# A change to a kernel

A Trainium2 kernel in raw Bass. Each change is traced through the code before it is run; then its result is given, and at the end why.

## The inputs

From the reference program:

~~~python
kernel_name = 'mk_metaformer_d2_conv_nchw128_r2_4f5443'
~~~

The reference program's inputs, by name, type and shape:

~~~text
x: float32 [16, 64, 36, 100]
L0_conv_w_d: float32 [64, 64, 1, 9]
L0_conv_w_u: float32 [64, 64, 1, 9]
L0_conv_w_r: float32 [64, 64, 9, 1]
L0_conv_w_l: float32 [64, 64, 9, 1]
L0_ffn_gate_w: float32 [32, 64]
L0_ffn_gate_b: float32 [32]
L0_ffn_weight1: float32 [32, 65, 256]
L0_ffn_weight2: float32 [32, 257, 64]
L1_conv_w_d: float32 [64, 64, 1, 9]
L1_conv_w_u: float32 [64, 64, 1, 9]
L1_conv_w_r: float32 [64, 64, 9, 1]
L1_conv_w_l: float32 [64, 64, 9, 1]
L1_ffn_W: float32 [64, 64]
L1_ffn_V: float32 [64, 64]
L1_ffn_gamma: float32 [64]
L1_ffn_beta: float32 [64]
~~~

## The kernel

This version passes the check below. Parts that the changes do not touch are left out, as marked.

~~~python
import concourse.bass as bass
from concourse import mybir
from contextlib import ExitStack
B, C, H, W = 16, 64, 36, 100
HB = B // 2
S = H * W
HP, WP = H // 2, W // 2
SLOT = S // 2
HALF = (HB + 1) * SLOT
KT = 9
OFFS = (0, -2, -1, 1, 2)
NO = len(OFFS)
CH_ROWS = 4
CH = CH_ROWS * W
NCH = H // CH_ROWS
RING = 3
LANDED = 2 * 16
E, D1, HID, D2, TOPK = 32, C + 1, 256, 257, 8
NG = 4
TC = 120
NTC = S // TC
EDGE = 2
SPLIT_TAPS = 2 * 2 * NO * 128
SPLIT_LINES = 4 * HB * (WP + 2 * EDGE)
SEG = 30
BODY = 4
EPS_C, EPS_T, EPS_BN = 1e-6, 1e-5, 1e-5
GONE = -3e38
def metaformer(nc, x, conv_w, gate_w, gate_b, weight1, weight2, rnn_w, rnn_v, gamma, beta, out, t_dram, x1_dram, x2_dram):
    fp32, fp32r = mybir.dt.float32, mybir.dt.float32r
    ALU = mybir.AluOpType
    ACT = mybir.ActivationFunctionType
    ds = bass.ds
    with ExitStack() as ctx:
        def sb(name, shape):
            return ctx.enter_context(nc.sbuf_tensor(name, shape, fp32))
        def sem(name):
            return ctx.enter_context(nc.semaphore(name))
        img = sb("img", [128, 2 * HALF])
        with nc.sbuf_tensor("split", [128, SPLIT_TAPS + SPLIT_LINES], fp32r) as split:
            pass
        xl = sb("xl", [128, 2 * S])
        ring = sb("ring", [128, RING * CH])
        sq = sb("sq", [128, 2 * CH])
        sums = sb("sums", [128, RING * CH])
        rparts = ctx.enter_context(nc.sbuf_tensor("rparts", [128, 2 * CH], fp32r))
        rstd = sb("rstd", [128, CH])
        pick = sb("pick", [128, 254])
        spread = ctx.enter_context(nc.sbuf_tensor("spread", [128, 5 * 128], fp32r))
# ... lines 50 to 74 left out
        PS = [ctx.enter_context(nc.psum_tensor(f"ps{i}", [128, 512], fp32)) for i in range(8)]
        def half(buf, h):
            return buf[h * 64:(h + 1) * 64]
        wraw = xl[:, 0:2 * C * KT]
        wt = xl[0:64, 2 * C * KT:2 * C * KT + 2 * KT * 128].rearrange("p (a k s o) -> p a k s o", a=2, k=KT, s=2)
        hidden = xl[:, S + 1024:S + 2048]
        outt = xl[0:64, S + 2048:S + 2560]
        yb = xl[0:65, 0:BODY * SEG * B].rearrange("p (s t b) -> p s b t", s=BODY, b=B)
        x2b = xl[0:64, 1920:3840].rearrange("p (b t) -> p b t", b=B)
        ob = xl[0:64, 3840:5760].rearrange("p (b t) -> p b t", b=B)
        wsc = [xl[:, 5760 + h * 64:5824 + h * 64] for h in range(2)]
        wrow = xl[0:64, 5888:5952]
        taps_part = [split[:, p * 2 * NO * 128:(p + 1) * 2 * NO * 128] for p in range(2)]
        def split_line(h, part):
            n = HB * (WP + 2 * EDGE)
            a = SPLIT_TAPS + (2 * h + part) * n
            return split[:, a:a + n].rearrange("p (b j) -> p b j", b=HB)
        def line_pairs(h, part, d=0):
            return split_line(h, part)[:, :, EDGE + d:EDGE + d + WP]
        slots = img[:, :].rearrange("p (z b t) -> p z b t", z=2, b=HB + 1)
        lh = slots[:, 0, 1, 0:2 * NG * 128]
        def w1_at(e):
            if e < 28:
                return slots[0:D1, 0, 1 + 2 * (e // 7), (e % 7) * HID:(e % 7 + 1) * HID]
            b, a = (3, e - 28) if e < 31 else (5, 0)
            return slots[0:D1, 1, b, 16 * C + a * HID:16 * C + (a + 1) * HID]
        def w2_at(c, e):
            return slots[:, 1, 1 + 2 * (2 * c + e // 16), (e % 16) * C:(e % 16 + 1) * C]
        def b2_at(e, n=1):
            if e % 16 < 12:
                b, a = (7, 1)[e // 16], 16 * C + (e % 16) * C
            else:
                b, a = 5, 16 * C + HID + (e // 16) * 4 * C + (e % 16 - 12) * C
            return slots[0:1, 1, b, a:a + n * C]
# ... lines 109 to 131 left out
        ln = [Norm(i) for i in range(4)]
        state = [[sem(f"state{l}_{h}") for h in range(2)] for l in range(2)]
        hi = [[sem(f"hi{l}_{h}") for h in range(2)] for l in range(2)]
        lo = [[sem(f"lo{l}_{h}") for h in range(2)] for l in range(2)]
        taps_hi, taps_lo = ([sem(f"{n}{l}") for l in range(2)] for n in ("taps_hi", "taps_lo"))
        conv = [[sem(f"conv{l}_{h}") for h in range(2)] for l in range(2)]
        relaid = [[sem(f"relaid{l}_{h}") for h in range(2)] for l in range(2)]
        top_max, top_found, exp_done, replaced, inverse, kept_top, prob_ready = (
            sem(n) for n in ("top_max", "top_found", "exp_done", "replaced", "inverse", "kept_top", "prob_ready"))
        prob_saved = sem("prob_saved")
        transposed, pool_mm, pool_kept, pool_tr, pool_read = (
            sem(n) for n in ("transposed", "pool_mm", "pool_kept", "pool_tr", "pool_read"))
        tt_ready = [sem(f"tt_ready{j}") for j in range(2)]
        ew_dma, hid_mm, hid_act, eo_mm, outt_ready, lh_zero, lh_tr, lh_ready, lhg_ready = (
# ... lines 146 to 153 left out
        SPREAD = (PS[4], PS[7])
        STEPS = [H - 1, H - 2, W - 1, W - 2]
        LINES0 = [1, H, 2 * H - 1, 2 * H + W - 2]
        STEPS0 = [0, H - 1, 2 * H - 3, 2 * H + W - 4]
        LINES = 2 * H + 2 * W - 4
        assert LINES == LINES0[3] + STEPS[3]
        def nat(t):
            v = t if len(t.shape) == 3 else t.rearrange("b c h w -> b c (h w)")
            return v.rearrange("(h b) c t -> h c b t", h=2)
        def nat_all(t):
            return t.rearrange("b c t -> c b t")
        def rows_view(p, h):
            return img[p[0]:p[1], h * HALF:(h + 1) * HALF].rearrange("p (b r j) -> p b r j", r=H, j=WP)
        def cols_view(p, h):
            return img[p[0]:p[1], h * HALF:(h + 1) * HALF].rearrange("p (b r j) -> p b r j", r=W, j=HP)
        LOW, HIGH, ALL = (0, 64), (64, 128), (0, 128)
        SIDE = (LOW, HIGH)
        def shape_of(k):
            rows = k < 2
            view, n, pairs = (rows_view, H, WP) if rows else (cols_view, W, HP)
            if k % 2 == 0:
                return view, int(rows), (lambda s: s), (lambda s: s + 1), pairs
            return view, int(rows), (lambda s: s * -1 + (n - 1)), (lambda s: s * -1 + (n - 2)), pairs
        def each_step(eng, k, step):
            n, first = STEPS[k], sum(STEPS[:k])
            with eng.Fori(0, n // 2) as j:
                for u in range(2):
                    step(j * 2 + u, [PS[2 * ((first + u) % 2) + h] for h in range(2)])
            if n % 2:
                step(n - 1, [PS[2 * (first % 2) + h] for h in range(2)])
        SRC = [nat(x), nat(x), nat(t_dram), nat(x1_dram)]
        DST = [None, nat(t_dram), nat(x1_dram), nat(x2_dram)]
        EPS = [EPS_C, EPS_T, EPS_C, EPS_T]
        N2 = 2 * NCH
        def index(u, k):
            g, d, v = u
            return g * N2 + (d * N2 + v * NCH + k)
        def ring_use(u, k):
            g, d, v = u
            return g * (N2 // RING) + (d * N2 + v * NCH + k) // RING
        def units_before(u):
            g, d, v = u
            return g * 2 + (2 * d + v)
        def batch(i, u):
            g, d, v = u
            return g * 2 + (2 * d + v) if i != 2 else g * -2 + (HB - 1 - 2 * d - v)
        SCALE = NCH + 5
        PIECES = 2
        def behind(n, lag, units):
            k, j = n - lag, 0
            while k < 0:
                k, j = k + NCH, j + 1
            return units[j], k, (units + (None,))[j + 1]
        def pipeline(eng, i, phase, ending=None):
            if i == 1:
                with eng.Fori(0, NG) as g:
# ... lines 210 to 223 left out
        def stat_rows(v, k):
            return 2 * v + k % 2, 2 * (k // 2)
        def token_pieces(k):
            a, b = k * CH, (k + 1) * CH
            if b <= SLOT:
                return [(0, 0, a, CH)]
            if a >= SLOT:
                return [(0, 1, a - SLOT, CH)]
            return [(0, 0, a, SLOT - a), (SLOT - a, 1, 0, b - SLOT)]
        def slot_tokens(z, b, a, m):
            return slots[:, z, ds(b, 1), a:a + m].rearrange("p b t -> p (b t)")
        def whole(b):
            return slots[:, :, ds(b, 1), :].rearrange("p z b t -> p z (b t)")
        spare = slots[:, :, HB, :]
        def own(eng):
            eng.sem_inc(passed, 1)
        NIT = S // (BODY * SEG)
        HIT = NIT // 2
        block = ctx.enter_context(nc.Block())
        def sp_norm(sp, i, meanwhile=None):
            st = ln[i]
            def turn(g, final=False):
# ... lines 246 to 248 left out
                def chunk(t, n, h):
                    v, k = n // NCH, n % NCH
                    return t[h, :, ds(at[v], 1), k * CH:(k + 1) * CH].rearrange("c b t -> c (b t)")
                for n in range(N2):
# ... lines 253 to 256 left out
                    else:
                        sp.wait_ge(st.summed, g * N2 + (n + 1))
                        for h in range(2):
                            sp.dma_start(chunk(DST[i], n, h), half(sums, h)[:, r * CH:(r + 1) * CH]).then_inc(st.stored[r], 16)
                    if not final or n + RING < N2:
                        for h in range(2):
                            sp.dma_start(half(ring, h)[:, r * CH:(r + 1) * CH], chunk(SRC[i], n + RING, h)
                                         ).then_inc(st.loaded[r], 16)
            for r in range(RING):
                for h in range(2):
                    sp.dma_start(half(ring, h)[:, r * CH:(r + 1) * CH],
                                 SRC[i][h, :, batch(i, (0, 0, 0)), r * CH:(r + 1) * CH]).then_inc(st.loaded[r], 16)
            with sp.Fori(0, NG - 1) as g:
                turn(g)
# ... lines 271 to 276 left out
        def load_w1(sp, e0, n):
            slot = slots[0:D1, 0, 1 + 2 * (e0 // 7), 0:n * HID] if e0 < 28 else slots[0:D1, 1, 3 if n > 1 else 5, 16 * C:16 * C + n * HID]
            sp.dma_start(slot.rearrange("p (e h) -> p e h", e=n),
                         weight1[e0:e0 + n].rearrange("e d h -> d e h")).then_inc(ew_dma, 16)
        def load_b2(sp, e0, n):
            sp.dma_start(b2_at(e0, n).rearrange("p (e o) -> p e o", e=n),
                         weight2[e0:e0 + n, HID:D2, :].rearrange("e p o -> p e o")).then_inc(ew_dma, 16)
        def load_w2(sp, part):
            c, e0 = part // 2, 16 * (part % 2)
            sp.dma_start(slots[:, 1, 1 + 2 * part, 0:16 * C].rearrange("p (e o) -> p e o", e=16),
                         weight2[e0:e0 + 16, c * 128:(c + 1) * 128, :].rearrange("e p o -> p e o")).then_inc(ew_dma, 16)
# ... lines 288 to 300 left out
        def sp_taps(sp, l):
            for q in range(4):
                sp.dma_start(half(wraw, q % 2)[:, (q // 2) * C * KT:(q // 2 + 1) * C * KT],
                             conv_w[4 * l + q].rearrange("o i a b -> o (i a b)")).then_inc(wdma[l], 16)
        @block.sync
        def _(sp):
# ... lines 307 to 321 left out
            with sp.Fori(0, NIT) as i:
                sp.dma_start(x2b, nat_all(x2_dram)[:, :, ds(i * (BODY * SEG), BODY * SEG)]).then_inc(x2_in, 16)
                sp.wait_ge(added, i * BODY + 2 * BODY)
                sp.dma_start(nat_all(out.rearrange("b c h w -> b c (h w)"))[:, :, ds(i * (BODY * SEG), BODY * SEG)],
# ... lines 326 to 328 left out
        def _(pool):
            done = [0]
            def alone(ins):
                done[0] += 1
                ins.then_inc(pool_done, 1)
                pool.wait_ge(pool_done, done[0])
            for buf, value in ((ident, 0.0), (average, 0.0), (fold, 0.0), (gate, 0.0), (wbd, 0.0), (taps, 0.0), (ones, 1.0),
                               (pooled, 1.0)):
# ... lines 337 to 368 left out
            with pool.Fori(0, NG - 1) as g:
                pool.wait_ge(ln[2].summed, g * N2 + N2)
                own(pool)
                pool.tensor_copy(lhg[:, :], lh[:, ds(g * -256 + (NG - 2) * 256, 256)]).then_inc(lhg_ready, 1)
        def pe_taps(pe, l):
            pe.wait_ge(wdma[l], 64)
            wk = wraw.rearrange("p (a i k) -> p a k i", a=2, k=KT)
            for a in range(2):
                for k in range(KT):
                    if a == 1 and k % 4 == 0:
                        pe.wait_ge(wcp[l], k // 4 + 1)
                    last = pe.transpose(PS[4 + k // 4][0:64, (k % 4) * 128:(k % 4 + 1) * 128], wk[:, a, k, :], ident[:, :])
                    if k % 4 == 3 or k == KT - 1:
                        last.then_inc(wtr[l], 1)
        def pe_norm(pe, i, before=None, after=None, ending=None):
            st = ln[i]
            source = sums if DST[i] is not None else ring
            def phase(units):
                for n in range(NCH):
                    u, k, prev = behind(n, 0, units)
                    if u:
                        r = k % RING
                        if before:
                            for m in ((0, 1) if k == 0 else (k + 1,)):
                                if m < NCH:
                                    before(u, m)
                        if i == 0:
                            pe.wait_ge(st.loaded[r], (ring_use(u, k) + 1) * LANDED)
                        else:
                            pe.wait_ge(st.summed, index(u, k + 1))
                        if k >= RING or prev:
                            pe.wait_ge(st.kept, index(u, k - RING + 1))
                        pe.matmul(PS[r][:, 0:CH], centre[:, :], source[:, r * CH:(r + 1) * CH], start=True, stop=True
                                  ).then_inc(st.centred, 1)
                    u, k, prev = behind(n, SCALE, units)
                    if u:
                        q, p = stat_rows(u[2], k)
                        if i == 0 and k == 0 and not (prev or units[0][1]):
                            pe.wait_ge(spread_ready, 1)
                        if k == 0:
                            pe.wait_ge(st.rstd, units_before(u) * PIECES + PIECES)
                        if k >= 2 or prev:
                            pe.wait_ge(st.normed, index(u, k - 1))
                        for part in range(2):
                            last = pe.matmul(SPREAD[(u[2] * NCH + k) % 2][:, 0:CH], spread[32 * q:32 * q + 32, p * 64:p * 64 + 128],
                                             rparts[32 * q:32 * q + 32, part * CH:(part + 1) * CH],
                                             start=(part == 0), stop=(part == 1))
                        last.then_inc(st.spread, 1)
                    u, k, prev = behind(n, 2, units)
                    if u:
                        q, p = stat_rows(u[2], k)
                        c0 = 126 - 32 * (q % 2) - p
                        j = (u[2] * NCH + k) % 2
                        pe.wait_ge(st.squared, index(u, k + 1))
                        pe.matmul(PS[3][u[2] * 64:(u[2] + 1) * 64, 0:CH], pick[:, c0:c0 + 64], sq[:, j * CH:(j + 1) * CH],
                                  start=(k == 0), stop=(k == NCH - 1)).then_inc(st.var, 1)
                    u, k, prev = behind(n, SCALE + 2, units)
                    if u and after:
                        after(u, k, prev)
            pipeline(pe, i, phase, ending)
        def pe_rows(pe, l, k):
            def step(s, banks):
                for h in range(2):
                    acc = banks[h][:, 0:HB * WP].rearrange("p (b j) -> p b j", b=HB)
                    def products(tap_part, line_part):
                        for d in OFFS:
                            t0 = (k * NO + d + 2) * 128
                            ins = pe.matmul(acc, taps_part[tap_part][:, t0:t0 + 128], line_pairs(h, line_part, d),
                                            start=(tap_part == line_part == 0 and d == OFFS[0]),
                                            stop=(line_part == 1 and d == OFFS[-1]))
                        return ins
                    pe.wait_ge(hi[l][h], s + LINES0[k])
                    products(0, 0)
                    products(1, 0)
                    pe.wait_ge(lo[l][h], s + LINES0[k])
                    products(0, 1).then_inc(conv[l][h], 1)
            each_step(pe, k, step)
        def pe_columns(pe, l, k):
            view, s0, src, _, pairs = shape_of(k)
            with pe.Fori(0, STEPS[k]) as s:
                at = pe.snap(src(s))
                for h in range(2):
                    acc = PS[h][:, 0:HB * pairs].rearrange("p (b j) -> p b j", b=HB)
                    v = view(ALL, h)
                    pe.wait_ge(state[l][h], s + LINES0[k])
                    for n, d in enumerate(OFFS):
                        lo, hi = max(0, -d), min(pairs, pairs - d)
                        last = pe.matmul(acc[:, :, lo:hi], taps[:, (k * NO + d + 2) * 128:(k * NO + d + 3) * 128],
                                         v[:, s0:s0 + HB, ds(at, 1), lo + d:hi + d].rearrange("p b r j -> p b (r j)"),
                                         start=(n == 0), stop=(n == NO - 1))
                    last.then_inc(conv[l][h], 1)
        def pe_layer(pe, l):
            pe.wait_ge(taps_lo[l], 1)
            pe_rows(pe, l, 0)
            pe_rows(pe, l, 1)
            pe_columns(pe, l, 2)
            pe_columns(pe, l, 3)
        def logits(pe, u, k, prev):
            g, _, v = u
            if v == 0:
                return
            if k >= 2:
                pe.wait_ge(ln[1].taken, g * NCH + (k - 1))
            pe.wait_ge(ln[1].normed, index(u, k + 1))
            for v in range(2):
                last = pe.matmul(PS[5 + k % 2][:, 0:CH], gate[:, v * 128:(v + 1) * 128],
                                 xl[:, v * S + k * CH:v * S + (k + 1) * CH], start=(v == 0), stop=(v == 1))
            last.then_inc(ln[1].mixed, 1)
# ... lines 477 to 502 left out
        def mixture(pe, u, k):
            g, d, v = u
            n = v * NCH + k
            if n == 0:
                pe.wait_ge(lhg_ready, g + (d + 1))
            if n >= 2:
                pe.wait_ge(ln[2].summed, index(u, k - 1))
            for o, z, a, m in token_pieces(k):
                last = pe.matmul(PS[5 + n % 2][:, o:o + m], lhg[:, (1 - v) * 128:(2 - v) * 128],
                                 slot_tokens(z, g * -2 + (HB - 2 - 2 * d), a, m), start=True, stop=True)
            last.then_inc(ln[2].mixed, 1)
        def rnn_input(pe, u, k, prev):
            n = u[2] * NCH + k
            if k >= 2 or prev:
                pe.wait_ge(ln[3].taken, index(u, k - 1))
            pe.wait_ge(ln[3].normed, index(u, k + 1))
            for o, z, a, m in token_pieces(k):
                last = pe.matmul(PS[5 + n % 2][:, o:o + m], wbd[:, :], slot_tokens(z, batch(3, u), a, m), start=True, stop=True)
            last.then_inc(ln[3].mixed, 1)
        def fill_input(pe, bank, h, z, t0, s, c0, w, first):
            acc = PS[bank][0:64, 0:SEG * B].rearrange("p (t b) -> p b t", b=B)
            images = img[:, :].rearrange("p (z n) -> p z n", z=2)[:, ds(z, 1), s * SEG:s * SEG + HB * SLOT]
            tok = images.rearrange("p z (b t) -> p (z b) t", b=HB)[:, :, ds(t0 + c0, w)]
            pe.matmul(acc[:, h * HB:(h + 1) * HB, c0:c0 + w], wsc[h], tok, start=first, stop=True, skip_group_check=True)
        @block.tensor
        def _(pe):
# ... lines 529 to 601 left out
            pe.wait_ge(step_y, BODY * SEG)
            pe.sem_inc(seg_done, 1)
        def split_taps(act, l):
            act.wait_ge(taps_ready[l], 1)
            act.wait_ge(ln[2 * l].normed, NG * N2)
            act.activation(taps_part[0], taps[:, 0:2 * NO * 128], ACT.Copy).then_inc(taps_hi[l], 1)
        def act_relayout(act, l):
            relayout(act, l, 1, lambda o, a: act.activation(o, a, ACT.Copy))
        def relayout(eng, l, h, move):
            eng.wait_ge(state[l][h], LINES0[2] - 1)
            eng.wait_ge(lo[l][h], LINES0[2] - 1)
            eng.sem_inc(relaid[l][h], 1)
            with eng.Fori(0, HB) as b:
                eng.wait_ge(relaid[l][h], b + 1)
                own(eng)
                for hp in range(2):
                    for wp in range(2):
                        dst = cols_view(SIDE[hp], h)[:, ds(b, 1), wp::2, :].rearrange("p b w j -> p (b w) j")
                        src = rows_view(SIDE[wp], h)[:, ds(b + 1, 1), hp::2, :].rearrange("p b r j -> p j (b r)")
                        last = move(dst, src)
                last.then_inc(relaid[l][h], 1)
            eng.wait_ge(relaid[l][h], HB + 1)
            eng.sem_inc(state[l][h], 1)
        def act_norm(act, i, copy=False, ending=None):
            st = ln[i]
            def natural(u, k):
                r = k % RING
                if k >= RING or u[1] or u[2]:
                    act.wait_ge(st.stored[r], ring_use(u, k) * LANDED)
                    own(act)
                for h in range(2):
                    for hp in range(2):
                        dst = half(sums, h)[:, r * CH:(r + 1) * CH].rearrange("p (r w) -> p r w", w=W)[:, hp::2, :]
                        src = cols_view(SIDE[hp], h)[:, ds(batch(i, u), 1), :, k * (CH_ROWS // 2):(k + 1) * (CH_ROWS // 2)]
                        last = act.activation(dst, src.rearrange("p b w j -> p j (b w)"), ACT.Copy)
                last.then_inc(st.copied, 1)
            def phase(units):
                for n in range(NCH):
                    u, k, prev = behind(n, 0, units)
                    if u and copy:
                        natural(u, k)
                    u, k, prev = behind(n, 1, units)
                    if u:
                        j = (u[2] * NCH + k) % 2
                        act.wait_ge(st.centred, index(u, k + 1))
                        if k >= 2 or prev:
                            act.wait_ge(st.var, index(u, k - 1))
                        act.activation(sq[:, j * CH:(j + 1) * CH], PS[k % RING][:, 0:CH], ACT.Square).then_inc(st.squared, 1)
                        act.activation(xl[:, u[2] * S + k * CH:u[2] * S + (k + 1) * CH], PS[k % RING][:, 0:CH], ACT.Copy
                                       ).then_inc(st.kept, 1)
                    u, k, prev = behind(n, 3, units)
                    if u and k == NCH - 1:
                        act.wait_ge(st.var, index(u, NCH))
                        act.activation(half(rstd, u[2]), half(PS[3], u[2])[:, 0:CH], ACT.Sqrt, bias=half(eps, u[2])[:, i:i + 1]
                                       ).then_inc(st.std, 1)
            pipeline(act, i, phase, ending)
        def take_logits(act, g, k):
            act.wait_ge(ln[1].mixed, g * NCH + (k + 1))
            for o, z, a, m in token_pieces(k):
                last = act.activation(spare[:, z, a:a + m], PS[5 + k % 2][:, o:o + m], ACT.Identity, bias=gbias[:, 0:1])
            last.then_inc(ln[1].taken, 1)
        def route(act, g):
            for k in range(NCH):
                take_logits(act, g, k)
            act.activation(warm[:, :], ones[0:1, 0:1], ACT.Exp)
            act.wait_ge(top_found, g + 1)
            own(act)
            act.activation(whole(2 * g), spare, ACT.Exp, bias=stat[:, 0:1], accum_out=stat[:, 1:2]).then_inc(exp_done, 1)
            sums_stored(act, g)
            for c in range(1, NTC, 2):
                take_transposed(act, g, c, lambda o, a: act.activation(o, a, ACT.Copy))
            act.wait_ge(pool_mm, g * NTC + NTC)
            act.activation(tt_pool, PS[0][:, 0:128], ACT.Copy).then_inc(pool_kept, 1)
            act.wait_ge(pool_tr, g + 1)
            for v in range(2):
                for h in range(2):
                    last = act.activation(pooled[0:C, ds(g * 128 + (2 * v + h) * E, E)],
                                          half(PS[1], h)[:, v * 64 + h * E:v * 64 + (h + 1) * E], ACT.Copy)
            last.then_inc(pool_read, 1)
            act.wait_ge(prob_saved, g + 1)
            own(act)
        def sums_stored(eng, g):
            for r in range(RING):
                eng.wait_ge(ln[1].stored[r], g * (LANDED * N2 // RING) + LANDED * N2 // RING)
            own(eng)
        def take_transposed(eng, g, c, move):
            eng.wait_ge(transposed, g * NTC + (c + 1))
            if c >= RING:
                eng.wait_ge(pool_mm, g * NTC + (c - RING + 1))
            move(tt[:, (c % RING) * 384:(c % RING + 1) * 384], PS[5 + c % RING][0:TC, 0:384]).then_inc(tt_ready[c % 2], 1)
        @block.scalar
        def _(act):
            act.wait_ge(setup_dma, 80)
            act.wait_ge(consts, 1)
            act.wait_ge(taps_ready[0], 1)
            act_norm(act, 0)
            split_taps(act, 0)
            act_relayout(act, 0)
            for h in range(2):
                act.wait_ge(state[0][h], LINES)
            act_norm(act, 1, copy=True, ending=lambda g: route(act, g))
            for j in range(2):
                act.wait_ge(hid_mm, j + 1)
                act.activation(hidden[:, j * 512:(j + 1) * 512], PS[j][:, :], ACT.Gelu).then_inc(hid_act, 1)
            act.wait_ge(taps_ready[1], 1)
            act_norm(act, 2)
            split_taps(act, 1)
            act_relayout(act, 1)
            for h in range(2):
                act.wait_ge(state[1][h], LINES)
            for r in range(RING):
                act.wait_ge(ln[2].stored[r], LANDED * NG * (N2 // RING))
            act_norm(act, 3, copy=True)
            act.wait_ge(bn_pe, 2)
            act.activation(bnm[0:64, 4:5], PS[7][0:64, 2:3], ACT.Sqrt, bias=eps[0:64, 4:5]).then_inc(bn_std, 1)
            act.wait_ge(rnn_ready, 1)
            act.activation(warm[:, :], ones[0:1, 0:1], ACT.Sigmoid)
            with act.Fori(0, NIT) as i:
                for s in range(BODY):
                    act.wait_ge(added, i * BODY + (s + 1))
# ... lines 722 to 744 left out
        def dve_norm(dve, i, later=None, ending=None):
            st = ln[i]
            def total(u, k):
                r = k % RING
                dve.wait_ge(st.loaded[r], (ring_use(u, k) + 1) * LANDED)
                if i == 2:
                    if k >= RING or u[1] or u[2]:
                        dve.wait_ge(st.stored[r], ring_use(u, k) * LANDED)
                    dve.wait_ge(st.mixed, index(u, k + 1))
                    add = PS[5 + (u[2] * NCH + k) % 2][:, 0:CH]
                else:
                    dve.wait_ge(st.copied, index(u, k + 1))
                    add = sums[:, r * CH:(r + 1) * CH]
                dve.tensor_tensor(sums[:, r * CH:(r + 1) * CH], add, ring[:, r * CH:(r + 1) * CH], ALU.add).then_inc(st.summed, 1)
            def scale(u, k, at):
                c0 = u[2] * S + k * CH
                xc, rs = xl[:, c0:c0 + CH], SPREAD[(u[2] * NCH + k) % 2][:, 0:CH]
# ... lines 762 to 768 left out
                elif i == 1:
                    last = dve.tensor_tensor(xc, xc, rs, ALU.mult)
                else:
                    for o, z, a, c in token_pieces(k):
                        last = dve.tensor_tensor(slot_tokens(z, batch(i, u), a, c), xc[:, o:o + c], rs[:, o:o + c], ALU.mult)
                last.then_inc(st.normed, 1)
            def phase(units):
                at = {}
                for u in units[1:]:
                    if u and i in (0, 2):
                        at[u[1:]] = batch(i, u) + 1 if isinstance(u[0], int) else dve.snap(batch(i, u) + 1)
                for n in range(NCH):
                    v, piece = None, 0
                    for p in range(PIECES):
                        u, k, _ = behind(n, 4 + p, units)
                        if u and k == NCH - 1:
                            v, piece = u, p
                    if v:
                        w0, w1 = CH * piece // PIECES, CH * (piece + 1) // PIECES
                        done = units_before(v) * PIECES + (piece + 1)
                        r0, high, low = half(rstd, v[2])[:, w0:w1], half(rparts, v[2])[:, w0:w1], half(rparts, v[2])[:, CH + w0:CH + w1]
                        dve.wait_ge(st.std, units_before(v) + 1)
                        dve.reciprocal(r0, r0).then_inc(st.inverse, 1)
                    u, k, _ = behind(n, 0, units)
                    if u and i > 0:
                        total(u, k)
                    u, k, _ = behind(n, SCALE + 1, units)
                    if u:
                        scale(u, k, at.get(u[1:]))
                    if v:
                        dve.wait_ge(st.inverse, done)
                        own(dve)
                        dve.tensor_copy(high, r0).then_inc(st.high, 1)
                    u, k, _ = behind(n, SCALE + 3, units)
                    if u and later:
                        later(u, k)
                    if v:
                        dve.wait_ge(st.high, done)
                        own(dve)
                        dve.tensor_tensor(low, r0, high, ALU.subtract).then_inc(st.rstd, 1)
            pipeline(dve, i, phase, ending)
        def dve_route(dve, g):
            dve.wait_ge(ln[1].taken, g * NCH + NCH)
            own(dve)
            dve.max(top8[:, :], spare).then_inc(top_max, 1)
            dve.wait_ge(top_max, g + 1)
            dve.tensor_scalar(stat[:, 0:1], top8[:, 0:1], -1.0, None, ALU.mult).then_inc(top_found, 1)
# ... lines 816 to 822 left out
            def keep_top(z):
                dve.scalar_tensor_tensor(out=spare[:, z], in0=other[:, z], scalar=GONE / 2, in1=whole(2 * g)[:, z],
                                         op0=ALU.is_lt, op1=ALU.mult).then_inc(kept_top, 1)
            def scale(z):
                dve.wait_ge(kept_top, g * 2 + (z + 1))
                if z == 0:
                    dve.wait_ge(inverse, g + 1)
                own(dve)
                dve.tensor_scalar(spare[:, z], spare[:, z], stat[:, 2:3], None, ALU.mult).then_inc(prob_ready, 1)
# ... lines 832 to 834 left out
            for c in range(0, NTC, 2):
                take_transposed(dve, g, c, lambda o, a: dve.tensor_copy(o, a))
                if c == 0:
                    keep_top(1)
                if c == 2:
                    scale(1)
        def split_low(dve, l, h, line, after):
            dve.wait_ge(hi[l][h], after)
            dve.wait_ge(state[l][h], after)
            own(dve)
            dve.tensor_tensor(line_pairs(h, 1), line, line_pairs(h, 0), ALU.subtract).then_inc(lo[l][h], 1)
        def dve_rows(dve, l, k):
            target = shape_of(k)[3]
            def step(s, banks):
                at = target(s) if isinstance(s, int) else dve.snap(target(s))
                for h in range(2):
                    acc = banks[h][:, 0:HB * WP].rearrange("p (b j) -> p b j", b=HB)
                    line = rows_view(ALL, h)[:, 1:1 + HB, ds(at, 1), :].rearrange("p b r j -> p b (r j)")
                    dve.wait_ge(conv[l][h], s + (STEPS0[k] + 1))
                    own(dve)
                    dve.scalar_tensor_tensor(out=line_pairs(h, 0), in0=acc, scalar=0.0, in1=line, op0=ALU.max, op1=ALU.add
                                             ).then_inc(hi[l][h], 1)
                    dve.scalar_tensor_tensor(out=line, in0=acc, scalar=0.0, in1=line, op0=ALU.max, op1=ALU.add
                                             ).then_inc(state[l][h], 1)
                    split_low(dve, l, h, line, s + (LINES0[k] + 1))
            each_step(dve, k, step)
        def dve_columns(dve, l, k):
            view, s0, _, target, pairs = shape_of(k)
            with dve.Fori(0, STEPS[k]) as s:
                at = dve.snap(target(s))
                for h in range(2):
                    acc = PS[h][:, 0:HB * pairs].rearrange("p (b j) -> p b j", b=HB)
                    line = view(ALL, h)[:, s0:s0 + HB, ds(at, 1), :].rearrange("p b r j -> p b (r j)")
                    dve.wait_ge(conv[l][h], s + (STEPS0[k] + 1))
                    dve.scalar_tensor_tensor(out=line, in0=acc, scalar=0.0, in1=line, op0=ALU.max, op1=ALU.add
                                             ).then_inc(state[l][h], 1)
        def dve_layer(dve, l):
            dve.wait_ge(ln[2 * l].normed, NG * N2)
            for h in range(2):
                dve.sem_inc(state[l][h], 1)
            for h in range(2):
                for part in range(2):
                    for at in (0, EDGE + WP):
                        dve.tensor_copy(split_line(h, part)[:, :, at:at + EDGE],
                                        pick[:, 0:HB * EDGE].rearrange("p (b j) -> p b j", b=HB))
                line = rows_view(ALL, h)[:, 1:1 + HB, 0, :]
                dve.tensor_copy(line_pairs(h, 0), line).then_inc(hi[l][h], 1)
                split_low(dve, l, h, line, 1)
            dve.wait_ge(taps_hi[l], 1)
            dve.tensor_tensor(taps_part[1], taps[:, 0:2 * NO * 128], taps_part[0], ALU.subtract).then_inc(taps_lo[l], 1)
            dve_rows(dve, l, 0)
            dve_rows(dve, l, 1)
            relayout(dve, l, 0, lambda o, a: dve.tensor_copy(o, a))
            dve_columns(dve, l, 2)
            dve_columns(dve, l, 3)
        def bn_take(dve, u, k):
            g, d, v = u
            dve.wait_ge(ln[3].mixed, index(u, k + 1))
            dve.bn_stats(bns[:, ds(g * (N2 * 6) + (d * N2 + v * NCH + k) * 6, 6)], PS[5 + (v * NCH + k) % 2][:, 0:CH]
                         ).then_inc(ln[3].taken, 1)
        @block.vector
        def _(dve):
# ... lines 897 to 926 left out
            def link(ins, n):
                ins.then_inc(bn_step, 1)
                dve.wait_ge(bn_step, n)
# ... lines 930 to 933 left out
            dve.scalar_tensor_tensor(out=bnm[:, 3:4], in0=bnm[:, 2:3], scalar=bnm[:, 2:3], in1=bnm[:, 1:2],
                                     op0=ALU.mult, op1=ALU.add).then_inc(bn_dve, 1)
            dve.wait_ge(bn_std, 1)
            link(dve.reciprocal(bnm[0:64, 5:6], bnm[0:64, 4:5]), 2)
# ... lines 938 to 951 left out
            with dve.Fori(0, NIT) as i:
                dve.wait_ge(x2_in, i * 16 + 16)
                dve.wait_ge(out_st, i * 16 + 16)
                for s in range(BODY):
                    dve.wait_ge(seg_done, i * BODY + (s + 2))
                    dve.tensor_tensor(ob[:, :, s * SEG:(s + 1) * SEG], x2b[:, :, s * SEG:(s + 1) * SEG], yb[0:64, s, :, :],
                                      ALU.add).then_inc(added, 1)
_INS = ['x', 'L0_conv_w_d', 'L0_conv_w_u', 'L0_conv_w_r', 'L0_conv_w_l', 'L0_ffn_gate_w', 'L0_ffn_gate_b', 'L0_ffn_weight1',
        'L0_ffn_weight2', 'L1_conv_w_d', 'L1_conv_w_u', 'L1_conv_w_r', 'L1_conv_w_l', 'L1_ffn_W', 'L1_ffn_V', 'L1_ffn_gamma',
        'L1_ffn_beta']
_OUTS = [((B, C, H, W), 'float32')]
def kernel(**inputs):
# ... lines 964 to 969 left out
    for name in _INS:
        v = _np.ascontiguousarray(inputs[name])
        arrays[f"in_{name}_dram"] = v
        a[name] = nc.dram_tensor(f"in_{name}_dram", v.shape, _mybir.dt.from_np(v.dtype), kind="ExternalInput").ap()
    outs = [nc.dram_tensor(f"out_{i}_dram", shape, _mybir.dt.from_np(_np.dtype(dtype)), kind="ExternalOutput").ap()
            for i, (shape, dtype) in enumerate(_OUTS)]
    scratch = [nc.dram_tensor(f"{n}_dram", (B, C, S), _mybir.dt.float32, kind="Internal").ap() for n in ("t", "x1", "x2")]
# ... lines 977 to 982 left out
~~~

## The check

Each version is built for the chip and then run in the instruction-level simulator with its race detector on. The run must end, and the outputs must be finite and agree with the reference within bounds. A version can fail by a data race, a semaphore race, a deadlock, NaN or inf, wrong values, a read of memory that it has not written, or a refusal by the build. The simulator fills memory that was never written with NaN and refuses most reads of bytes that still belong to an earlier tile.

## Change 1, to the kernel above

~~~diff
--- before.py
+++ after.py
@@ -84,6 +84,8 @@
         ob = xl[0:64, 3840:5760].rearrange("p (b t) -> p b t", b=B)
         wsc = [xl[:, 5760 + h * 64:5824 + h * 64] for h in range(2)]
         wrow = xl[0:64, 5888:5952]
+        swap = [xl[0:64, h * HB * WP:(h + 1) * HB * WP].rearrange("p (b j) -> p b j", b=HB) for h in range(2)]
+        column = [xl[:, 1024 + h * HB * HP:1024 + (h + 1) * HB * HP].rearrange("p (b j) -> p b j", b=HB) for h in range(2)]
         taps_part = [split[:, p * 2 * NO * 128:(p + 1) * 2 * NO * 128] for p in range(2)]
         def split_line(h, part):
             n = HB * (WP + 2 * EDGE)
@@ -136,6 +138,7 @@
         taps_hi, taps_lo = ([sem(f"{n}{l}") for l in range(2)] for n in ("taps_hi", "taps_lo"))
         conv = [[sem(f"conv{l}_{h}") for h in range(2)] for l in range(2)]
         relaid = [[sem(f"relaid{l}_{h}") for h in range(2)] for l in range(2)]
+        put_back = [[sem(f"put_back{l}_{h}") for h in range(2)] for l in range(2)]
         top_max, top_found, exp_done, replaced, inverse, kept_top, prob_ready = (
             sem(n) for n in ("top_max", "top_found", "exp_done", "replaced", "inverse", "kept_top", "prob_ready"))
         prob_saved = sem("prob_saved")
@@ -165,15 +168,22 @@
         def rows_view(p, h):
             return img[p[0]:p[1], h * HALF:(h + 1) * HALF].rearrange("p (b r j) -> p b r j", r=H, j=WP)
         def cols_view(p, h):
-            return img[p[0]:p[1], h * HALF:(h + 1) * HALF].rearrange("p (b r j) -> p b r j", r=W, j=HP)
+            return img[p[0]:p[1], h * HALF:(h + 1) * HALF].rearrange("p (b j x) -> p b j x", j=HP, x=W)
         LOW, HIGH, ALL = (0, 64), (64, 128), (0, 128)
         SIDE = (LOW, HIGH)
-        def shape_of(k):
-            rows = k < 2
-            view, n, pairs = (rows_view, H, WP) if rows else (cols_view, W, HP)
-            if k % 2 == 0:
-                return view, int(rows), (lambda s: s), (lambda s: s + 1), pairs
-            return view, int(rows), (lambda s: s * -1 + (n - 1)), (lambda s: s * -1 + (n - 2)), pairs
+        FIRST_SLOT = (0, 1)
+        def row_of(k):
+            return (lambda s: s + 1) if k == 0 else (lambda s: s * -1 + (H - 2))
+        def column_x(k, q, u):
+            if k == 2:
+                return q + WP if u == 0 else q + 1
+            return q * -1 + (WP - 1) if u == 0 else q * -1 + (W - 2)
+        def each_column(eng, k, step):
+            with eng.Fori(0, STEPS[k] // 2) as q:
+                for u in range(2):
+                    step(q * 2 + u, eng.snap(column_x(k, q, u)))
+            if STEPS[k] % 2:
+                step(STEPS[k] - 1, column_x(k, STEPS[k] // 2, 0))
         def each_step(eng, k, step):
             n, first = STEPS[k], sum(STEPS[:k])
             with eng.Fori(0, n // 2) as j:
@@ -444,18 +454,15 @@
                     products(0, 1).then_inc(conv[l][h], 1)
             each_step(pe, k, step)
         def pe_columns(pe, l, k):
-            view, s0, src, _, pairs = shape_of(k)
             with pe.Fori(0, STEPS[k]) as s:
-                at = pe.snap(src(s))
                 for h in range(2):
-                    acc = PS[h][:, 0:HB * pairs].rearrange("p (b j) -> p b j", b=HB)
-                    v = view(ALL, h)
+                    acc = PS[h][:, 0:HB * HP].rearrange("p (b j) -> p b j", b=HB)
                     pe.wait_ge(state[l][h], s + LINES0[k])
+                    own(pe)
                     for n, d in enumerate(OFFS):
-                        lo, hi = max(0, -d), min(pairs, pairs - d)
+                        lo, hi = max(0, -d), min(HP, HP - d)
                         last = pe.matmul(acc[:, :, lo:hi], taps[:, (k * NO + d + 2) * 128:(k * NO + d + 3) * 128],
-                                         v[:, s0:s0 + HB, ds(at, 1), lo + d:hi + d].rearrange("p b r j -> p b (r j)"),
-                                         start=(n == 0), stop=(n == NO - 1))
+                                         column[h][:, :, lo + d:hi + d], start=(n == 0), stop=(n == NO - 1))
                     last.then_inc(conv[l][h], 1)
         def pe_layer(pe, l):
             pe.wait_ge(taps_lo[l], 1)
@@ -606,22 +613,57 @@
             act.wait_ge(ln[2 * l].normed, NG * N2)
             act.activation(taps_part[0], taps[:, 0:2 * NO * 128], ACT.Copy).then_inc(taps_hi[l], 1)
         def act_relayout(act, l):
-            relayout(act, l, 1, lambda o, a: act.activation(o, a, ACT.Copy))
-        def relayout(eng, l, h, move):
-            eng.wait_ge(state[l][h], LINES0[2] - 1)
-            eng.wait_ge(lo[l][h], LINES0[2] - 1)
-            eng.sem_inc(relaid[l][h], 1)
-            with eng.Fori(0, HB) as b:
-                eng.wait_ge(relaid[l][h], b + 1)
-                own(eng)
-                for hp in range(2):
-                    for wp in range(2):
-                        dst = cols_view(SIDE[hp], h)[:, ds(b, 1), wp::2, :].rearrange("p b w j -> p (b w) j")
-                        src = rows_view(SIDE[wp], h)[:, ds(b + 1, 1), hp::2, :].rearrange("p b r j -> p j (b r)")
-                        last = move(dst, src)
-                last.then_inc(relaid[l][h], 1)
-            eng.wait_ge(relaid[l][h], HB + 1)
-            eng.sem_inc(state[l][h], 1)
+            SWAPS = 3
+            def pair_part(h, side, m, row):
+                rows = img[SIDE[side][0]:SIDE[side][1], h * HALF:(h + 1) * HALF].rearrange("p (b m x) -> p b m x", m=HP, x=W)
+                s0 = FIRST_SLOT[l]
+                return rows[:, s0:s0 + HB, ds(m, 1), row * WP:(row + 1) * WP].rearrange("p b m x -> p b (m x)")
+            def exchange(h, m, moves, done):
+                for n, (to, frm) in enumerate(moves):
+                    if n or not isinstance(done, int):
+                        act.wait_ge(relaid[l][h], done + n)
+                        own(act)
+                    act.activation(to, frm, ACT.Copy).then_inc(relaid[l][h], 1)
+            def rows_done(h, count):
+                act.wait_ge(state[l][h], count)
+                act.wait_ge(lo[l][h], count)
+                own(act)
+            def swap_pair(m, count, done):
+                m = m if isinstance(m, int) else act.snap(m)
+                for h in range(2):
+                    odd, even = pair_part(h, 0, m, 1), pair_part(h, 1, m, 0)
+                    rows_done(h, count)
+                    exchange(h, m, ((swap[h], odd), (odd, even), (even, swap[h])), done)
+            swap_pair(HP - 1, LINES0[1] + 1, 0)
+            with act.Fori(0, HP - 2) as q:
+                swap_pair(q * -1 + (HP - 2), q * 2 + (LINES0[1] + 3), q * SWAPS + SWAPS)
+            done = (HP - 1) * SWAPS
+            for h in range(2):
+                act.wait_ge(relaid[l][h], done)
+                act.activation(swap[h], pair_part(h, 1, 0, 0), ACT.Copy).then_inc(relaid[l][h], 1)
+            for h in range(2):
+                odd, even = pair_part(h, 0, 0, 1), pair_part(h, 1, 0, 0)
+                rows_done(h, LINES0[2] - 1)
+                act.wait_ge(relaid[l][h], done + 1)
+                act.activation(even, odd, ACT.Copy).then_inc(relaid[l][h], 1)
+                act.wait_ge(relaid[l][h], done + 2)
+                act.activation(odd, swap[h], ACT.Copy).then_inc(relaid[l][h], 1)
+        def act_columns(act, l, k):
+            def step(s, x):
+                for h in range(2):
+                    act.wait_ge(state[l][h], s + (LINES0[k] + 1))
+                    own(act)
+                    act.activation(column_at(l, h, x), column[h], ACT.Copy).then_inc(put_back[l][h], 1)
+            each_column(act, k, step)
+        def act_layer(act, l):
+            act_relayout(act, l)
+            act_columns(act, l, 2)
+            act_columns(act, l, 3)
+            for h in range(2):
+                act.wait_ge(put_back[l][h], 1 + STEPS[2] + STEPS[3])
+        def column_at(l, h, x):
+            s0 = FIRST_SLOT[l]
+            return cols_view(ALL, h)[:, s0:s0 + HB, :, ds(x, 1)].rearrange("p b j x -> p b (j x)")
         def act_norm(act, i, copy=False, ending=None):
             st = ln[i]
             def natural(u, k):
@@ -629,11 +671,12 @@
                 if k >= RING or u[1] or u[2]:
                     act.wait_ge(st.stored[r], ring_use(u, k) * LANDED)
                     own(act)
+                slot = batch(i, u) + FIRST_SLOT[i // 2]
                 for h in range(2):
                     for hp in range(2):
-                        dst = half(sums, h)[:, r * CH:(r + 1) * CH].rearrange("p (r w) -> p r w", w=W)[:, hp::2, :]
-                        src = cols_view(SIDE[hp], h)[:, ds(batch(i, u), 1), :, k * (CH_ROWS // 2):(k + 1) * (CH_ROWS // 2)]
-                        last = act.activation(dst, src.rearrange("p b w j -> p j (b w)"), ACT.Copy)
+                        rows = half(sums, h)[:, r * CH:(r + 1) * CH].rearrange("p (r j v) -> p r v j", j=WP, v=2)
+                        src = cols_view(SIDE[hp], h)[:, ds(slot, 1), k * (CH_ROWS // 2):(k + 1) * (CH_ROWS // 2), :]
+                        last = act.activation(rows[:, hp::2, :, :], src.rearrange("p b j (v x) -> p (b j) v x", v=2), ACT.Copy)
                 last.then_inc(st.copied, 1)
             def phase(units):
                 for n in range(NCH):
@@ -696,9 +739,7 @@
             act.wait_ge(taps_ready[0], 1)
             act_norm(act, 0)
             split_taps(act, 0)
-            act_relayout(act, 0)
-            for h in range(2):
-                act.wait_ge(state[0][h], LINES)
+            act_layer(act, 0)
             act_norm(act, 1, copy=True, ending=lambda g: route(act, g))
             for j in range(2):
                 act.wait_ge(hid_mm, j + 1)
@@ -706,9 +747,7 @@
             act.wait_ge(taps_ready[1], 1)
             act_norm(act, 2)
             split_taps(act, 1)
-            act_relayout(act, 1)
-            for h in range(2):
-                act.wait_ge(state[1][h], LINES)
+            act_layer(act, 1)
             for r in range(RING):
                 act.wait_ge(ln[2].stored[r], LANDED * NG * (N2 // RING))
             act_norm(act, 3, copy=True)
@@ -776,7 +815,8 @@
                 at = {}
                 for u in units[1:]:
                     if u and i in (0, 2):
-                        at[u[1:]] = batch(i, u) + 1 if isinstance(u[0], int) else dve.snap(batch(i, u) + 1)
+                        slot = batch(i, u) + FIRST_SLOT[i // 2]
+                        at[u[1:]] = slot if isinstance(u[0], int) else dve.snap(slot)
                 for n in range(NCH):
                     v, piece = None, 0
                     for p in range(PIECES):
@@ -843,13 +883,15 @@
             dve.wait_ge(state[l][h], after)
             own(dve)
             dve.tensor_tensor(line_pairs(h, 1), line, line_pairs(h, 0), ALU.subtract).then_inc(lo[l][h], 1)
+        def row_at(l, h, r):
+            s0 = FIRST_SLOT[l]
+            return rows_view(ALL, h)[:, s0:s0 + HB, ds(r, 1), :].rearrange("p b r j -> p b (r j)")
         def dve_rows(dve, l, k):
-            target = shape_of(k)[3]
             def step(s, banks):
-                at = target(s) if isinstance(s, int) else dve.snap(target(s))
+                at = row_of(k)(s) if isinstance(s, int) else dve.snap(row_of(k)(s))
                 for h in range(2):
                     acc = banks[h][:, 0:HB * WP].rearrange("p (b j) -> p b j", b=HB)
-                    line = rows_view(ALL, h)[:, 1:1 + HB, ds(at, 1), :].rearrange("p b r j -> p b (r j)")
+                    line = row_at(l, h, at)
                     dve.wait_ge(conv[l][h], s + (STEPS0[k] + 1))
                     own(dve)
                     dve.scalar_tensor_tensor(out=line_pairs(h, 0), in0=acc, scalar=0.0, in1=line, op0=ALU.max, op1=ALU.add
@@ -859,15 +901,15 @@
                     split_low(dve, l, h, line, s + (LINES0[k] + 1))
             each_step(dve, k, step)
         def dve_columns(dve, l, k):
-            view, s0, _, target, pairs = shape_of(k)
-            with dve.Fori(0, STEPS[k]) as s:
-                at = dve.snap(target(s))
+            def step(s, x):
                 for h in range(2):
-                    acc = PS[h][:, 0:HB * pairs].rearrange("p (b j) -> p b j", b=HB)
-                    line = view(ALL, h)[:, s0:s0 + HB, ds(at, 1), :].rearrange("p b r j -> p b (r j)")
+                    acc = PS[h][:, 0:HB * HP].rearrange("p (b j) -> p b j", b=HB)
                     dve.wait_ge(conv[l][h], s + (STEPS0[k] + 1))
-                    dve.scalar_tensor_tensor(out=line, in0=acc, scalar=0.0, in1=line, op0=ALU.max, op1=ALU.add
+                    dve.wait_ge(put_back[l][h], s + (STEPS0[k] - STEPS0[2] + 1))
+                    own(dve)
+                    dve.scalar_tensor_tensor(out=column[h], in0=acc, scalar=0.0, in1=column_at(l, h, x), op0=ALU.max, op1=ALU.add
                                              ).then_inc(state[l][h], 1)
+            each_column(dve, k, step)
         def dve_layer(dve, l):
             dve.wait_ge(ln[2 * l].normed, NG * N2)
             for h in range(2):
@@ -877,14 +919,17 @@
                     for at in (0, EDGE + WP):
                         dve.tensor_copy(split_line(h, part)[:, :, at:at + EDGE],
                                         pick[:, 0:HB * EDGE].rearrange("p (b j) -> p b j", b=HB))
-                line = rows_view(ALL, h)[:, 1:1 + HB, 0, :]
+                line = row_at(l, h, 0)
                 dve.tensor_copy(line_pairs(h, 0), line).then_inc(hi[l][h], 1)
                 split_low(dve, l, h, line, 1)
             dve.wait_ge(taps_hi[l], 1)
             dve.tensor_tensor(taps_part[1], taps[:, 0:2 * NO * 128], taps_part[0], ALU.subtract).then_inc(taps_lo[l], 1)
             dve_rows(dve, l, 0)
             dve_rows(dve, l, 1)
-            relayout(dve, l, 0, lambda o, a: dve.tensor_copy(o, a))
+            for h in range(2):
+                dve.wait_ge(relaid[l][h], 3 * HP)
+                dve.tensor_copy(column[h], column_at(l, h, 0)).then_inc(state[l][h], 1)
+                dve.sem_inc(put_back[l][h], 1)
             dve_columns(dve, l, 2)
             dve_columns(dve, l, 3)
         def bn_take(dve, u, k):
~~~

### Trace

**1. The diff, hunk by hunk.**
- Views: `swap[h]` = `xl[0:64, 400h:400h+400]` and `column[h]` = `xl[:, 1024+144h:1024+144h+144]`.
- Semaphores: four `put_back` are added.
- `cols_view` becomes (b, j, x) with j=18, x=100. `shape_of` goes; `FIRST_SLOT`, `row_of`, `column_x`, `each_column` come.
- `pe_columns`: the moving operand is `column[h]`, and the output is `PS[h]`.
- `relayout` gives way to an in-place pair exchange on ACT counted by `relaid`; `act_columns`, `act_layer` and `column_at` are new.
- `natural`: new source pattern and slot.
- `act_norm` callers: the `state >= LINES` waits go into `act_layer`.
- `dve_norm`: slot is `batch + FIRST_SLOT[i // 2]`.
- `dve_rows`, `dve_columns`, `dve_layer`: slots, `column`, `put_back`.

**2. The new layout.** In rows, side 0 holds even w and side 1 odd w, at x = w//2. Pair m has row 2m at x 0..49 and row 2m+1 at 50..99. Exchanging (side 0, odd row) with (side 1, even row) leaves side 0 with row 2m only, and column w at x = w//2 + 50(w%2). `column_x(2, q, 0)` = q+50 is w = 2q+1, and u=1 gives q+1, w = 2q+2. The odd last step is `column_x(2, 49, 0)` = 99, w = 99. For k=3, 49-q is w = 98-2q and 98-q is w = 97-2q. These are the right targets, within bounds.

**3. Row counts for the exchange.** LINES0 = [1, 36, 71, 170], STEPS = [35, 34, 99, 98], STEPS0 = [0, 35, 69, 168]. The upward step s finishes row 34-s and brings `state` to 37+s. The first pair (rows 34, 35) waits for 37. Trip q handles m = 16-q and waits for 39+2q; row 32-2q is step 2+2q, count 39+2q. At q=15 the count is 69, row 2. The last pair waits for 70, row 1; row 0 is not written by the upward pass. `lo` at the same count covers the read of the row by `split_low`. The image rows themselves are safe.

**4. `relaid`.** Seventeen pairs give 51, then three more give 54 = `3 * HP`. Inside the loop the waits are 3q+3+n, and only ACT increments. No other increment can meet them.

**5. `state`, `conv`, `put_back`.** After the rows `state` is 70; the DVE copy into `column[h]` makes it 71, which PE awaits for s=0. DVE then waits for `conv` 70 and `put_back` 1, its own increment. ACT awaits `state` 72 before its first `put_back` increment, so the two incrementers are ordered. Middle trip k=2, s=50: PE awaits 121, DVE awaits `conv` 120 and `put_back` 51. Last trip k=3, s=97: DVE awaits `put_back` 98+99 = 197, ACT awaits `state` 268 and ends at 198 = 1+99+98. No cycle appears.

**6. Who owns the bytes of `swap` and `column`?** `xl` as norm scratch is finished, since `split_taps` waits `act.wait_ge(ln[2 * l].normed, NG * N2)`. The question is whether another name covers the same bytes. The allocation reads:

`with nc.sbuf_tensor("split", [128, SPLIT_TAPS + SPLIT_LINES], fp32r) as split:` / `pass` / `xl = sb("xl", [128, 2 * S])`.

The context of `split` closes at once, so its space is deallocated, yet its views stay in use. `xl` is the next allocation, after `img` in both cases. It therefore takes the place that `split` had: an intentional alias, which also explains why `split_taps` has to wait for the last use of `xl`. Element i of `split` is element i of `xl`, both being 4 bytes.

**7. The map of that alias.** SPLIT_TAPS = 2·2·5·128 = 2560 and SPLIT_LINES = 4·8·54 = 1728. `taps_part[0]` is elements 0..1279, `taps_part[1]` is 1280..2559, and the lines are 2560..4287. In `taps_part[0]` the tap is at `t0 = (k * NO + d + 2) * 128`: k=0 fills 0..639, k=1 fills 640..1279 (d=-2 at 640, d=-1 at 768, d=0 at 896).

`swap[0]` is 0..399, all within k=0 taps. `swap[1]` is 400..799, so elements 640..799 on partitions 0..63 lie in the k=1 taps: all of d=-2 and 32 columns of d=-1.

**8. Are the k=1 taps still needed when `swap[1]` is written?** The first `swap_pair(HP - 1, LINES0[1] + 1, 0)` runs once `state[l][1]` and `lo[l][1]` reach 37, after upward step 0. PE then has steps 1..33 to do. Each runs `products(0, 0)` and `products(0, 1)`, which read `taps_part[0][:, 640:1280]` for both h. PE step 1 waits for `hi[l][h]` 37 and `lo[l][h]` 37 only; ACT waits for the same counts before its copy `(swap[h], odd)`. No wait in `pe_rows` names `relaid`, and no wait in `act_relayout` ahead of its writes of `swap[1]` covers the end of PE's row pass. So ACT's write of `xl[0:64, 640:800]` and PE's reads of `taps_part[0]` are unordered. Engines run independently and meet only through semaphores, as the Trainium skill's architecture page states. The finding is a data race in layer 0. Every later exchange writes `swap[1]` again beside later row steps, and the altered weights would also give wrong values.

**9. Do the k=0 taps under `swap` stay safe?** The wait for `lo` 37 is behind `conv` 36, and that is behind all of PE's k=0 reads. That part closes, as it does for both `swap[0]` and the lower part of `swap[1]`.

**10. `column` under the alias.** It is 1024..1311, over k=1 taps and the first 32 elements of `taps_part[1]`. DVE writes it only after `relaid` 54, which needs `state` and `lo` at 70, after every row matmul has signalled `conv`. The row taps are then dead. This one is ordered.

**11. Remaining places.** Norm 0 now writes slots 0..7 and norm 1 reads 0..7, leaving slot 8 for `spare`. Norm 2 writes batch+1 and norm 3 reads batch+1 while writing batch, a slot whose earlier reader has already finished. In `natural`, source and destination both have shape [64, 2, 2, 50] with w = 2x+v. `PS[h]` is rewritten only after the `state` wait. Parts of `dve_norm` and its `scale` are left out; nothing found depends on them.

**12. Weighing.** Counts, column order and slots hold. The one fault is `swap[1]` reaching 160 elements past the k=0 taps into live k=1 taps. It is unordered on every schedule, and the race detector should meet it at the first exchange, before any output can be compared. Wrong values would be the secondary symptom. The forecast is a data race.

Verdict before the run: it fails with a data race (chance of passing: 6 in 100).

### Result

The version read memory that it had not written, or went out of bounds.

~~~text
RuntimeError: Attempt to read data for sbuf tensor split (id: 7) accessed memory that's potentially conflicting with
  - xl (line 36, 
~~~

## Trying a fix

Step 8 found it. The message names `split` (id: 7) as the tensor read and `xl` as the conflicting one, which fits PE reading k=1 taps 640..799 under `swap[1]`. "line 36" belongs to `xl`; the text is cut there. The scratch needs dead bytes.

~~~diff
--- before.py
+++ after.py
@@ -85,5 +85,5 @@
         wsc = [xl[:, 5760 + h * 64:5824 + h * 64] for h in range(2)]
         wrow = xl[0:64, 5888:5952]
-        swap = [xl[0:64, h * HB * WP:(h + 1) * HB * WP].rearrange("p (b j) -> p b j", b=HB) for h in range(2)]
+        swap = [xl[0:64, h * 1408:h * 1408 + HB * WP].rearrange("p (b j) -> p b j", b=HB) for h in range(2)]
         column = [xl[:, 1024 + h * HB * HP:1024 + (h + 1) * HB * HP].rearrange("p (b j) -> p b j", b=HB) for h in range(2)]
         taps_part = [split[:, p * 2 * NO * 128:(p + 1) * 2 * NO * 128] for p in range(2)]
~~~

`swap[0]` keeps 0..399, and `swap[1]` moves to 1408..1807, inside the k=0 taps of `taps_part[1]` (1280..1919) and clear of `column`, which ends at 1311. Those taps are dead once `lo` reaches 37, since that follows `conv` 36. No space or count is added. The remaining risk is a fault in the exchange or column pass that the early stop hid, or a left-out user of these bytes. Chance of passing: 80 in 100.

The patched version passed the check.

The pass confirms that moving `swap[1]` off the live taps cures the fault, and that no later fault that this check finds was hidden behind it; the patched version was not run on a chip. That no left-out line uses elements 1408..1807 in that time rests on this pass, not on printed code. It adds no order and gives up no overlap or part of the change. `swap[0]` and `column` need no mending: the taps under them are dead before they are written.

## Why change 1 failed

The deciding rule, read from the check together with the message: the simulator refuses most reads, through one tensor, of bytes last written through another that overlays it. The overlay alone is not refused, since the kernel before the change passed with it. Before the change no printed line wrote `xl` during the row pass. `relayout` moved data only within `img`, so the split views kept their bytes although the context of `split` had closed.

A chip would be harmed too: those tap weights are overwritten while still needed, and the Trainium skill's architecture page calls unsynchronised concurrent access a real hazard. Chip run: not run.

The trace in hindsight. Steps 6 to 8 found the true overlap and the right copy. The miss is step 12: "the race detector should meet it at the first exchange". It was assumed that the race detector reports first. The check itself says the simulator "refuses most reads of bytes that still belong to an earlier tile", and step 6 had already set `split` and `xl` on the same bytes as two tensors. A PE read of `split` after an ACT write through `xl` falls under that refusal even if the two were ordered, so the refused read could be forecast.

Step 10 reaches a sound end by a weak reason. `relaid[l][0]` can reach 54 when only h=0 has reached 70, while PE may still read taps for h=1. What orders the write of `column[0]` is the vector queue: `dve_rows` waits for `conv[l][1]` in its last step before that copy. The patched version leaves `column` where it was and passes, which agrees with that end.

To carry over. When a change places new scratch in a tensor that overlays another tensor whose views stay in use, compare its byte range with each live part of the other. If a live part is overwritten and then read under its old name, for most reads allow for the simulator's ownership refusal and not only for a race.
